# A change to a kernel

A Trainium2 kernel in raw Bass. Each change is traced through the code before it is run; then its result is given, and at the end why.

## The inputs

The reference program's inputs, by name, type and shape:

~~~text
x: float32 [1, 2048, 256]
ctx_2048: float32 [1, 1601, 512]
mask_S_fk1: float32 [2048]
mask_S_fk0: float32 [2048]
L0_xattn_Wq: float32 [256, 1024]
L0_xattn_Wk: float32 [512, 1024]
L0_xattn_Wv: float32 [512, 1024]
L0_xattn_Wo: float32 [1024, 256]
L0_xattn_bo: float32 [256]
L0_xattn_token_indices_A: int32 [2]
L0_xattn_token_indices_B: int32 [2]
L1_xattn_wq: float32 [256, 256]
L1_xattn_wk: float32 [512, 64]
L1_xattn_wv: float32 [512, 64]
L1_xattn_wo: float32 [256, 256]
L1_xattn_norm_w: float32 [256]
L2_xattn_Wq: float32 [256, 1024]
L2_xattn_Wk: float32 [512, 1024]
L2_xattn_Wv: float32 [512, 1024]
L2_xattn_Wo: float32 [1024, 256]
L2_xattn_bo: float32 [256]
L2_xattn_token_indices_A: int32 [2]
L2_xattn_token_indices_B: int32 [2]
L3_xattn_Wq: float32 [256, 1024]
L3_xattn_Wk: float32 [512, 1024]
L3_xattn_Wv: float32 [512, 1024]
L3_xattn_Wo: float32 [1024, 256]
L3_xattn_bo: float32 [256]
L3_xattn_token_indices_A: int32 [2]
L3_xattn_token_indices_B: int32 [2]
~~~

## The kernel

This version passes the check below. Parts that the changes do not touch are left out, as marked.

~~~python
from contextlib import ExitStack
import numpy as np
import concourse.bass as bass
from concourse import mybir
from concourse.alu_op_type import AluOpType as ALU
F32 = mybir.dt.float32
F32R = mybir.dt.float32r
I32 = mybir.dt.int32
ACT = mybir.ActivationFunctionType
AX = mybir.AxisListType
P128 = 128
BIG, HEADS, D = 3, 16, 64
GROUPS, D1 = 4, 16
ROUNDS = HEADS // GROUPS
NQ, NK, C, CC = 2048, 1601, 256, 512
PAIRS = HEADS // 2
QT, KT = NQ // P128, -(-NK // P128)
KREST = NK - (KT - 1) * P128
KP = NK + 1
KCH = [(0, 402), (402, 400), (802, 400), (1202, 400)]
TOK = 10
JQ = NQ // 512
CT, CCT = C // P128, CC // P128
NP = 6
STEPS = 2 * KT
UNITS = 2 * STEPS
SUNITS = QT * len(KCH)
SUPPRESS, SCALE, EPS = 20.0, 0.125, 1e-5
NROWS = 5
NONE = 4096
SCALE1 = D1 ** -0.5
QD = 32
MROW = 3 * QD + D1
GUNITS = KT * JQ
GSTEPS = range(1, KT - 1)
def s_units(step):
    first, steps = 2, STEPS - 2
    if step < first:
        return range(0)
    a, b = step - first, step - first + 1
    return range(a * SUNITS // steps, b * SUNITS // steps)
def adds(alone):
    owner = {}
    for u in range(UNITS):
        t, jj = u // 2 % KT, u % 2
        if t > 0:
            busy = u > 2 * KT and 3 <= t <= 8
            owner[u] = "dve" if jj == 1 and t >= 2 and (alone or t % 2 == 0 and not busy) else "pool"
    at = {u: UNITS if u == max(v for v in owner if owner[v] == e) else u + 1 for u, e in owner.items()}
    return owner, at
def g_s_units(t):
    if t not in GSTEPS:
        return []
    a = t - GSTEPS.start
    return list(range(a * SUNITS // len(GSTEPS), (a + 1) * SUNITS // len(GSTEPS)))
def number(eng, v):
    return v if isinstance(v, int) else eng.snap(v)
def words(ap):
    return ap.bitcast(F32)
def rows_of(t):
    return KREST if t == KT - 1 else P128
class Pair:
    def __init__(self, eng, n, start, ahead=()):
        self.eng, self.n, self.start, self.made = eng, n, start, {}
        self.ahead = {(m, c): number(eng, n * m + c) for m, c in ahead}
    def wait(self, sem, per_pair, plus):
        plus += self.start.get(sem.name, 0)
        if (per_pair, plus) in self.ahead:
            self.eng.wait_ge(sem, self.ahead[per_pair, plus])
            return
        if per_pair not in self.made:
            self.made[per_pair] = number(self.eng, self.n * per_pair)
        self.eng.wait_ge(sem, self.made[per_pair] + plus)
def attention_layers(nc, a):
    with ExitStack() as ctx:
        def sb(name, shape, dt=F32):
            return ctx.enter_context(nc.sbuf_tensor(name, shape, dt))
        start = {}
        def sem(name):
            return ctx.enter_context(nc.semaphore(name))
        def from_one(name):
            start[name] = 1
            return sem(name)
        ctxT = sb("ctxT", [128, CCT, KP])
        xacc = sb("xacc", [128, CT, NQ])
        xq = sb("xq", [128, CT, NQ])
        ident = sb("ident", [128, 128])
        ones = sb("ones", [128, 128])
        wk = sb("wk", [128, CCT, 128])
        wv = sb("wv", [128, CCT, 128])
        wq = sb("wq", [128, CT, 128])
        wo = sb("wo", [128, C])
        rawK = sb("rawK", [128, KP])
        rawQ = sb("rawQ", [128, NQ])
        rawV = sb("rawV", [128, NK])
        V = sb("V", [128, KT, 128])
        Q1 = [sb(f"Q1_{b}", [128, NQ], F32R) for b in range(2)]
        Q2 = [sb(f"Q2_{b}", [128, NQ], F32R) for b in range(2)]
        K1 = [sb(f"K1_{b}", [128, KP], F32R) for b in range(2)]
        K2 = [sb(f"K2_{b}", [128, KP], F32R) for b in range(2)]
        KS = [sb(f"KS_{b}", [128, KP], F32R) for b in range(2)]
        P = sb("P", [128, NP, 512])
        acc = sb("acc", [128, 2, 2, 512])
        Oraw = sb("Oraw", [128, 2, 512])
        R = sb("R", [128, 512])
        On = sb("On", [128, NQ])
        mpart = sb("mpart", [128, QT, len(KCH)])
        negm = sb("negm", [128, QT])
        mrow = sb("mrow", [QT, 128], F32R)
        tok_i = sb("tok_i", [NROWS, 4], I32)
        tok = sb("tok", [NROWS, 8])
        first_row = sb("first_row", [NROWS, 1])
        nw = sb("nw", [128, CT])
        bo = sb("bo", [128, CT])
        sel = sb("sel", [128, 128])
        KG = [K1[0], K1[1], K2[0], K2[1]]
        gwk, gwv = (rawK[:, i * CCT * 128:(i + 1) * CCT * 128].rearrange("p (t m) -> p t m", m=128) for i in range(2))
        gwq = rawK[:, 2 * CCT * 128:(2 * CCT + CT) * 128].rearrange("p (t m) -> p t m", m=128)
        gwo = rawK[:, (2 * CCT + CT) * 128:(2 * CCT + CT) * 128 + C]
# ... lines 120 to 122 left out
        PG = [P[:, i, :] for i in range(NP)] + [acc[:, i // 2, i % 2, :] for i in range(3)]
        Z = acc[:, 1, 1, :]
        ST = [ctx.enter_context(nc.psum_tensor(f"ST{i}", [128, 512], F32)) for i in range(4)]
        SS = [ctx.enter_context(nc.psum_tensor(f"SS{i}", [128, 512], F32)) for i in range(2)]
        OB = ctx.enter_context(nc.psum_tensor("OB", [128, 512], F32))
        ZB = ctx.enter_context(nc.psum_tensor("ZB", [128, 512], F32))
        GB = [SS[0], SS[1], OB, ZB]
        GS = [SS[0], SS[1], ZB]
# ... lines 131 to 148 left out
        act_kq = sem("act_kq")
# ... lines 150 to 155 left out
        act_hi = sem("act_hi")
        d_hi = [sem("d_hi_even"), sem("d_hi_odd")]
        dve_lo = sem("dve_lo")
# ... lines 159 to 173 left out
        dve_on = from_one("dve_on")
# ... lines 175 to 197 left out
        gpool_on = sem("gpool_on")
        def add_unit(eng, name, pr, g, u, alone):
            owner, at = adds(alone)
            if owner.get(u) != name:
                return
            t, out, done = u // 2 % KT, acc[0:rows_of(u // 2 % KT), u // (2 * KT), u % 2, :], acc_sem[name]
            raised = at[u] - max([at[v] for v in owner if owner[v] == name and v < u], default=0)
            pr.wait(act_p, 2 * UNITS, g * UNITS + u + 1)
            if t == 1:
                pr.wait(pe_z, 4, 2 * g)
                eng.tensor_tensor(out, P[:, (u - 2) % NP, :], P[:, u % NP, :], ALU.add).then_inc(done, raised)
            else:
                pr.wait(acc_sem[owner[u - 2]], 2 * UNITS, g * UNITS + at[u - 2])
                eng.tensor_tensor(out, out, P[0:rows_of(t), u % NP, :], ALU.add).then_inc(done, raised)
        def wait_added(pr, g, u, alone):
            owner, at = adds(alone)
            u = u + 2 if u // 2 % KT == 0 else u
            pr.wait(acc_sem[owner[u]], 2 * UNITS, g * UNITS + at[u])
        block = ctx.enter_context(nc.Block())
        x_land = [rawQ[:, :].rearrange("p (t c) -> p t c", c=C), On[:, :].rearrange("p (t c) -> p t c", c=C)]
        ctx_land = [P[:, i, :] for i in range(6)] + [acc[:, i // 2, i % 2, :] for i in range(4)] \
            + [Oraw[:, i, :] for i in range(2)] + [R[0:KREST, :]]
        XH = QT // 2
        x_out = xq[:, :, :].rearrange("p a b -> p (a b)").rearrange("p (t c) -> p t c", c=C)
        @block.sync
        def _(sp):
# ... lines 224 to 238 left out
            for b in range(2):
                o = 64 * (1 - b)
                for r in range(4):
                    sp.dma_start(words(Q2[b][o + 1 + r:o + 2 + r, :]), words(Q1[r % 2][r // 2:r // 2 + 1, :])).then_inc(d_biasrow, 16)
            sp.wait_ge(d_biasrow, 128)
            def load_kq(n):
                sp.dma_start(wk[:, :, :], a["wk"][n, :, :, :]).then_inc(d_wkq, 16)
                sp.dma_start(wq[:, :, :], a["wq"][n, :, :, :]).then_inc(d_wkq, 16)
            def max_row(b, pr, g):
                pr.wait(dve_mrow, 2, g + 1)
                o = 64 * (1 - b)
                sp.dma_start(words(Q2[b][o:o + 1, :]).rearrange("o (t p) -> o t p", p=128), words(mrow[:, :])).then_inc(d_m, 16)
            def copy_hi(pr, g):
                b = g % 2
                own, other = slice(64 * b, 64 * b + 64), slice(64 * (1 - b), 64 * (1 - b) + 64)
                pr.wait(act_hi, 4, 2 * g + 1)
                sp.dma_start(words(KS[b][own, :]), words(K1[b][own, :])).then_inc(d_hi[b], 16)
                sp.dma_start(words(K1[b][other, :]), words(K1[b][own, :])).then_inc(d_hi[b], 16)
                pr.wait(act_hi, 4, 2 * g + 2)
                sp.dma_start(words(Q2[b][own, :]), words(Q1[b][own, :])).then_inc(d_hi[b], 16)
            def pair(l, p, last):
                n = number(sp, l * PAIRS + p)
                n1, n2 = number(sp, n + 1), number(sp, n + 2)
                pr = Pair(sp, n, start, [(2, 3), (8, 9)] + ([] if last else [(8, 16), (2, 4), (4, 8)]))
                max_row(1, pr, 1)
                if not last:
                    copy_hi(pr, 2)
                    pr.wait(pe_kq, 8, 16)
                    load_kq(n2)
                    max_row(0, pr, 2)
                    copy_hi(pr, 3)
                    pr.wait(pe_v, 4, 8)
                    sp.dma_start(wv[:, :, :], a["wv"][n2, :, :, :]).then_inc(d_wv, 16)
                pr.wait(pe_o, 8, 8)
                sp.dma_start(wo[:, :], a["wo"][n1, :, :]).then_inc(d_wo, 16)
            def big_layer(l):
                n0 = number(sp, l * PAIRS)
                n1 = number(sp, n0 + 1)
                written, rows_made = number(sp, l * (8 * PAIRS) + 1), number(sp, l * TOK + TOK)
                pr = Pair(sp, n0, start, [(8, 8), (4, 4), (2, 2)])
                sp.wait_ge(pe_o, written)
                sp.dma_start(rawK[0:NROWS, :], a["key"][:, :]).then_inc(d_layer, 16)
                sp.dma_start(tok_i[:, :], a["tok"][l, :, :]).then_inc(d_layer, 16)
                sp.dma_start(bo[:, :], a["bo"][l, :, :]).then_inc(d_layer, 16)
                sp.wait_ge(dve_tok, rows_made)
                for b in range(2):
                    o = 64 * (1 - b)
                    sp.dma_start(words(K2[b][o:o + NROWS, :]), words(K1[1][0:NROWS, :])).then_inc(d_ext, 16)
                    sp.dma_start(words(KS[b][o + 1:o + NROWS, :]), words(K1[1][1:NROWS, :])).then_inc(d_ext, 16)
                copy_hi(pr, 0)
                pr.wait(pe_kq, 8, 8)
                load_kq(n1)
                pr.wait(pe_v, 4, 4)
                sp.dma_start(wv[:, :, :], a["wv"][n1, :, :, :]).then_inc(d_wv, 16)
                copy_hi(pr, 1)
                max_row(0, pr, 0)
                with sp.Fori(0, PAIRS - 1) as p:
                    pair(l, p, False)
                pair(l, PAIRS - 1, True)
            def stack(to, hi, lo, order, done):
                for i, part in enumerate(order):
                    rows = QD if i < 3 else D1
                    src = (hi, lo)[part]
                    sp.dma_start(words(to[i * QD:i * QD + rows, :]), src[0:rows, :]).then_inc(done, 16)
            def group_q(pr, h):
                g = h % GROUPS
                if g == 0:
                    pr.wait(gdve_q, 4, 4 * (h // GROUPS + 1))
                elif h >= 2:
                    pr.wait(gpe_st, GROUPS * GUNITS, (h - 1) * GUNITS)
                q = slice(g * QD, g * QD + QD)
                stack(Q1[h % 2], words(Q4hi[q, :]), words(Q4lo[q, :]), (0, 1, 0, 1), gd_q)
            def group_max(pr, h):
                pr.wait(gdve_mrow, GROUPS, h + 1)
                sp.dma_start(words(Q1[h % 2][MROW:MROW + 1, :]).rearrange("o (t p) -> o t p", p=128),
                             words(mrow[:, :])).then_inc(gd_m, 16)
# ... lines 315 to 374 left out
            def pair(n, last):
                pr = Pair(gp, n, start)
                for g in range(2):
                    for u in range(UNITS):
                        add_unit(gp, "pool", pr, g, u, last and g == 1)
            def big_layer(l):
                with gp.Fori(0, PAIRS - 1) as p:
                    pair(number(gp, l * PAIRS + p), False)
                pair(number(gp, l * PAIRS + PAIRS - 1), True)
            def group_divide(pr, h):
                g = h % GROUPS
                pr.wait(gdve_r, GROUPS, h + 1)
                if g == 0 and h > 0:
                    pr.wait(gpe_o, 8, 8 * (h // GROUPS))
                for j in range(JQ):
                    q = slice(j * QD, j * QD + QD)
                    gp.tensor_tensor(On[g * QD:g * QD + QD, j * 512:(j + 1) * 512], Oraw[q, h % 2, :], R[q, :],
                                     ALU.mult).then_inc(gpool_on, 1)
# ... lines 393 to 412 left out
        def _(pe):
# ... lines 414 to 434 left out
            NSET = QT // 2 + KT + 1
            def project_kq(pr, n, first_waits):
                pr.wait(d_wkq, 32, 32 * (n + 1))
                for i in range(8):
# ... lines 439 to 441 left out
                    else:
                        pr.wait(act_kq, 8, 8 * n + i - 3)
                    b = ST[i % 4]
                    if i < 4:
# ... lines 446 to 456 left out
            def project_v(pr, n, first_waits):
                pr.wait(d_wv, 16, 16 * (n + 1))
                for i, (o, w) in enumerate(KCH):
                    first_waits(i)
                    w = min(w, NK - o)
                    for ct in range(CCT):
                        last = pe.matmul(ST[i][:, 0:w], wv[:, ct, :], ctxT[:, ct, o:o + w],
                                         start=ct == 0, stop=ct == CCT - 1)
                    last.then_inc(pe_v, 1)
                    yield i
            def transpose_v(pr, n):
                for i in range(4):
                    pr.wait(act_vraw, 4, 4 * n + min(i + 2, 4))
                    for t in range(4 * i, min(4 * i + 4, KT)):
                        k, c = rows_of(t), t - 4 * i
                        last = pe.transpose(ST[i][0:k, c * 128:(c + 1) * 128], rawV[:, t * 128:t * 128 + k], ident[:, :])
                    last.then_inc(pe_vt, 1)
            def s_tile(pr, g, i):
                b = g % 2
                if i == 0:
                    pr.wait(d_hi[b], 48, 48 * (g // 2 + 1))
                    pr.wait(dve_mrow, 2, g)
                    pr.wait(dve_s, 2 * SUNITS, g * SUNITS)
                if i >= 2:
                    pr.wait(dve_s, 2 * SUNITS, g * SUNITS + i - 1)
                qt, (o, w) = i // len(KCH), KCH[i % len(KCH)]
                pe.matmul(SS[i % 2][:, 0:w], Q2[b][:, qt * 128:(qt + 1) * 128], KS[b][:, o:o + w],
                          start=True, stop=True).then_inc(pe_s, 1)
            def transpose_max(pr, g):
                pr.wait(dve_m, 2, g + 1)
                pe.transpose(SS[0][0:QT, 0:128], negm[:, :], ident[:, :]).then_inc(pe_m, 1)
            def sums(pr, g, c2, alone=False):
                for jj in range(2):
                    wait_added(pr, g, (c2 + 1) * 2 * KT - 2 + jj, alone)
                pr.wait(dve_r, 4, 2 * g + c2)
                for jj in range(2):
                    last = pe.matmul(ZB[64 * jj:64 * jj + 64, :], ones[:, 0:64], acc[:, c2, jj, :],
                                     start=True, stop=True)
                last.then_inc(pe_z, 1)
            def attend(pr, g, bank_free, other):
                b = g % 2
                def scores(s, jj):
                    c2, t = s // KT, s % KT
                    k, u, j = rows_of(t), 2 * s + jj, 2 * c2 + jj
                    if u >= 4:
                        pr.wait(act_p, 2 * UNITS, g * UNITS + u - 3)
                    else:
                        bank_free(u)
                    bank = ST[u % 4][0:k, :]
                    pe.matmul(bank, K1[b][:, t * 128:t * 128 + k], Q1[b][:, j * 512:(j + 1) * 512],
                              start=True, stop=False)
                    pe.matmul(bank, K2[b][:, t * 128:t * 128 + k], Q2[b][:, j * 512:(j + 1) * 512],
                              start=False, stop=True).then_inc(pe_st, 1)
                def s_next(tiles, last=False):
                    for i in tiles if last else tiles[:1]:
                        s_tile(pr, other, i)
                    return tiles[1:]
                pr.wait(dve_lo, 16, 8 * (g + 1))
                pr.wait(d_m, 32, 16 * (g + 1))
                for jj in range(2):
                    scores(0, jj)
                if g == 1:
                    sums(pr, 0, 1)
                for s in range(STEPS):
                    c2, t = s // KT, s % KT
                    k = rows_of(t)
                    tiles = [] if other is None else list(s_units(s))
                    for jj in range(2):
                        if s + 1 < STEPS:
                            scores(s + 1, jj)
                        tiles = s_next(tiles)
                    pr.wait(act_p, 2 * UNITS, g * UNITS + 2 * s + 2)
                    if t == 0:
                        pr.wait(act_o, 4, 2 * g + c2)
                    for jj in range(2):
                        last = pe.matmul(OB[64 * jj:64 * jj + 64, :], V[0:k, t, 64 * b:64 * b + 64],
                                         P[0:k, (2 * s + jj) % NP, :], start=t == 0, stop=t == KT - 1)
                    last.then_inc(pe_pv, 1)
                    s_next(tiles, last=True)
                    if s == KT + 3:
                        sums(pr, g, 0, other is None)
            def output(pr, bank_free):
                pr.wait(d_wo, 16, 16)
                pr.wait(dve_on, 8, 8)
                for i in range(CT * JQ):
                    ct, j = i // JQ, i % JQ
                    if i >= 4:
                        pr.wait(dve_x, 8, i - 3)
                    else:
                        bank_free(i)
                    pe.matmul(ST[i % 4][:, :], wo[:, ct * 128:(ct + 1) * 128], On[:, j * 512:(j + 1) * 512],
                              start=True, stop=True).then_inc(pe_o, 1)
            def pair(l, p, last):
                pr = Pair(pe, number(pe, l * PAIRS + p), start)
                pr.wait(act_v, 4, 4)
                attend(pr, 0, lambda u: pr.wait(dve_x, 8, u - 3), 1)
                if last:
                    transpose_max(pr, 1)
                    attend(pr, 1, lambda u: None, None)
                    sums(pr, 1, 1, True)
                    output(pr, lambda i: pr.wait(act_p, 2 * UNITS, 2 * UNITS) if i == 0 else None)
                else:
                    for i in project_kq(pr, 1, lambda: pr.wait(act_p, 2 * UNITS, UNITS)):
                        if i == 0:
                            transpose_max(pr, 1)
                    attend(pr, 1, lambda u: pr.wait(act_kq, 8, 13 + u), 2)
                    for i in project_v(pr, 1, lambda i: pr.wait(act_p, 2 * UNITS, 2 * UNITS) if i == 0 else None):
                        if i == 0:
                            transpose_max(pr, 2)
                            sums(pr, 1, 1)
                    transpose_v(pr, 1)
                    output(pr, lambda i: pr.wait(act_v, 4, 5 + i))
            def big_layer(l):
                pe.wait_ge(act_set, NSET)
                pe.wait_ge(dve_x, number(pe, l * (8 * PAIRS) + start["dve_x"]))
                pr = Pair(pe, number(pe, l * PAIRS), start)
                for i in project_kq(pr, 0, lambda: None):
                    if i == 3:
                        pe.wait_ge(dve_xq, number(pe, l + 1))
                pe.wait_ge(d_ext, number(pe, l * 64 + 64))
                v = project_v(pr, 0, lambda i: pr.wait(act_kq, 8, 5 + i))
                for i in range(SUNITS):
                    s_tile(pr, 0, i)
                    if i % 8 == 7 and i < 40:
                        next(v, None)
                    if i == 47:
                        transpose_v(pr, 0)
                transpose_max(pr, 0)
                with pe.Fori(0, PAIRS - 1) as p:
                    pair(l, p, False)
                pair(l, PAIRS - 1, True)
            def group_project(pr, rnd):
                pr.wait(gd_wq, 16, 16 * (rnd + 1))
                for j in range(JQ):
                    for ct in range(CT):
                        last = pe.matmul(ST[j][:, :], gwq[:, ct, :], xq[:, ct, j * 512:(j + 1) * 512],
                                         start=ct == 0, stop=ct == CT - 1)
                    last.then_inc(gpe_q, 1)
            def group_s(pr, h, i):
# ... lines 596 to 599 left out
                if i >= len(GS):
                    pr.wait(gdve_s, GROUPS * SUNITS, h * SUNITS + i - len(GS) + 1)
                elif h > 0:
                    pr.wait(gdve_s, GROUPS * SUNITS, h * SUNITS)
                if i == 2 and h > 1:
                    pr.wait(gact_z, GROUPS, h - 1)
                qt, (o, w) = i // len(KCH), KCH[i % len(KCH)]
                pe.matmul(GS[i % len(GS)][:, 0:w], Q1[h % 2][0:MROW, qt * 128:(qt + 1) * 128], KG[h % GROUPS][0:MROW, o:o + w],
                          start=True, stop=True).then_inc(gpe_s, 1)
            def group_transpose_max(pr, h):
                pr.wait(gdve_m, GROUPS, h + 1)
                pe.transpose(SS[0][0:QT, 0:128], negm[:, :], ident[:, :]).then_inc(gpe_m, 1)
            def group_sums(pr, h):
                pr.wait(gact_o, GROUPS, h + 1)
                if h > 0:
                    pr.wait(gact_z, GROUPS, h)
                pe.matmul(ZB[:, :], sel[:, :], Oraw[:, h % 2, :], start=True, stop=True).then_inc(gpe_z, 1)
            def group_attend(pr, h, other, bank_free=lambda j: None):
                g = h % GROUPS
                def scores(t, j):
                    k = rows_of(t)
                    if t > 0:
                        pr.wait(gact_p, GROUPS * GUNITS, h * GUNITS + JQ * (t - 1) + j + 1)
                    pe.matmul(ST[j][0:k, :], KG[g][0:MROW + 1, t * 128:t * 128 + k],
                              Q1[h % 2][0:MROW + 1, j * 512:(j + 1) * 512], start=True, stop=True).then_inc(gpe_st, 1)
                pr.wait(gd_m, GROUPS * 16, 16 * (h + 1))
                for j in range(JQ):
                    bank_free(j)
                    scores(0, j)
                for t in range(KT):
# ... lines 630 to 639 left out
                    tiles = tiles[1:]
                    pr.wait(gact_p, GROUPS * GUNITS, h * GUNITS + JQ * (t + 1))
                    if t == 0 and h > 0:
                        group_sums(pr, h - 1)
# ... lines 644 to 651 left out
            def group_output(pr):
                pr.wait(gd_wo, 16, 16)
                pr.wait(gpool_on, 4 * GROUPS, 4 * GROUPS)
                for i in range(CT * JQ):
                    ct, j = i // JQ, i % JQ
                    if i >= 4:
                        pr.wait(gdve_x, 8, i - 3)
                    pe.matmul(ST[i % 4][:, :], gwo[:, ct * 128:(ct + 1) * 128], On[:, j * 512:(j + 1) * 512],
                              start=True, stop=True).then_inc(gpe_o, 1)
                pr.wait(gdve_x, 8, 8)
            def all_p(pr, h):
                pr.wait(gact_p, GROUPS * GUNITS, (h + 1) * GUNITS)
# ... lines 664 to 721 left out
            for t in range(QT):
                if t >= 4:
                    pe.wait_ge(dve_out, t - 3)
                for ct in range(CT):
                    last = pe.transpose(ST[t % 4][:, ct * 128:(ct + 1) * 128], xacc[:, ct, t * 128:(t + 1) * 128],
                                        ident[:, :])
                last.then_inc(pe_out, 1)
        @block.scalar
        def _(act):
            act.sem_inc(act_o, 1)
            def copy(out, in_):
                return act.activation(out, in_, ACT.Copy)
            for i in range(QT // 2):
                act.wait_ge(pe_set, i + 1)
                copy(xacc[:, :, 2 * i * 128:(2 * i + 2) * 128].rearrange("p c (t q) -> p c t q", t=2),
                     ST[i % 4][:, :].rearrange("p (t c q) -> p c t q", t=2, c=2)).then_inc(act_set, 1)
            for t in range(KT):
                i = QT // 2 + t
                k = rows_of(t)
                act.wait_ge(pe_set, i + 1)
                copy(ctxT[:, :, t * 128:t * 128 + k],
                     ST[i % 4][:, :].rearrange("p (c k) -> p c k", c=CCT)[:, :, 0:k]).then_inc(act_set, 1)
            copy(ctxT[:, :, NK:KP], ST[(QT // 2 + KT - 1) % 4][:, :].rearrange("p (c k) -> p c k", c=CCT)
                 [:, :, KREST - 1:KREST]).then_inc(act_set, 1)
            def raw_kq(pr, n, which):
                for i in which:
                    pr.wait(pe_kq, 8, 8 * n + i + 1)
                    if i < 4:
                        o, w = KCH[i]
                        copy(rawK[:, o:o + w], ST[i % 4][:, 0:w]).then_inc(act_kq, 1)
                    else:
                        copy(rawQ[:, (i - 4) * 512:(i - 3) * 512], ST[i % 4][:, :]).then_inc(act_kq, 1)
            def hi(pr, g, dst, raw):
                own = slice(64 * (g % 2), 64 * (g % 2) + 64)
                copy(dst[g % 2][own, :], raw[own, :]).then_inc(act_hi, 1)
            def raw_v(pr, n):
                for i, (o, w) in enumerate(KCH):
                    w = min(w, NK - o)
                    pr.wait(pe_v, 4, 4 * n + i + 1)
                    copy(rawV[:, o:o + w], ST[i][:, 0:w]).then_inc(act_vraw, 1)
            def tiles_v(pr, n):
                for i in range(4):
                    pr.wait(pe_vt, 4, 4 * n + i + 1)
                    c = min(4, KT - 4 * i)
                    k = rows_of(4 * i + c - 1)
                    copy(V[0:k, 4 * i:4 * i + c, :], ST[i][0:k, 0:c * 128].rearrange("k (t d) -> k t d", d=128))\
                        .then_inc(act_v, 1)
            def take_o(pr, g, c2):
                pr.wait(pe_pv, 2 * STEPS, g * STEPS + (c2 + 1) * KT)
                pr.wait(dve_on, 8, 4 * g)
                copy(Oraw[:, c2, :], OB[:, :]).then_inc(act_o, 1)
            def attend(pr, g, alone):
                for s in range(STEPS):
                    k = rows_of(s % KT)
                    for jj in range(2):
                        u = 2 * s + jj
                        pr.wait(pe_st, 2 * UNITS, g * UNITS + u + 1)
                        v = u - NP
                        if v >= 0:
                            pr.wait(pe_pv, 2 * STEPS, g * STEPS + v // 2 + 1)
                            wait_added(pr, g, v, alone)
                        elif u == 0:
                            pr.wait(pe_pv, 2 * STEPS, g * STEPS)
                            for done in (pool_acc, dve_acc):
                                pr.wait(done, 2 * UNITS, g * UNITS)
                        act.activation(P[0:k, u % NP, :], ST[u % 4][0:k, :], ACT.Exp, scale=SCALE).then_inc(act_p, 1)
                    if s == KT:
                        take_o(pr, g, 0)
                take_o(pr, g, 1)
            def pair(l, p, last):
                pr = Pair(act, number(act, l * PAIRS + p), start)
                attend(pr, 0, False)
                if not last:
                    pr.wait(dve_lo, 16, 16)
                    raw_kq(pr, 1, range(0, 4))
                    pr.wait(pe_st, 2 * UNITS, UNITS)
                    pr.wait(act_kq, 8, 12)
                    hi(pr, 2, K1, rawK)
                    raw_kq(pr, 1, range(4, 8))
                    pr.wait(act_kq, 8, 16)
                    hi(pr, 2, Q1, rawQ)
                attend(pr, 1, last)
                if not last:
                    pr.wait(pe_st, 2 * UNITS, 2 * UNITS)
                    hi(pr, 3, K1, rawK)
                    raw_v(pr, 1)
                    hi(pr, 3, Q1, rawQ)
                    tiles_v(pr, 1)
            def big_layer(l):
                act.wait_ge(act_set, QT // 2 + KT + 1)
                act.wait_ge(dve_x, number(act, l * (8 * PAIRS) + start["dve_x"]))
                pr = Pair(act, number(act, l * PAIRS), start)
                act.wait_ge(dve_tok, number(act, l * TOK + TOK))
                raw_kq(pr, 0, range(0, 4))
                act.wait_ge(d_ext, number(act, l * 64 + 64))
                pr.wait(act_kq, 8, 4)
                hi(pr, 0, K1, rawK)
                raw_kq(pr, 0, range(4, 8))
                pr.wait(act_kq, 8, 8)
                hi(pr, 0, Q1, rawQ)
                raw_v(pr, 0)
                tiles_v(pr, 0)
                hi(pr, 1, K1, rawK)
                hi(pr, 1, Q1, rawQ)
                with act.Fori(0, PAIRS - 1) as p:
                    pair(l, p, False)
                pair(l, PAIRS - 1, True)
            def group_hi(pr, rnd):
                for j in range(JQ):
                    pr.wait(gpe_q, 4, 4 * rnd + j + 1)
                    if rnd > 0 and j == 0:
                        pr.wait(gd_q, GROUPS * 64, GROUPS * 64)
                    copy(Q4hi[:, j * 512:(j + 1) * 512], ST[j][:, :]).then_inc(gact_q, 1)
            def group_take_z(pr, h):
                pr.wait(gpe_z, GROUPS, h + 1)
                if h > 0:
                    pr.wait(gdve_r, GROUPS, h)
                copy(Z, ZB[:, :]).then_inc(gact_z, 1)
            def group_attend(pr, h):
                for t in range(KT):
                    k = rows_of(t)
                    for j in range(JQ):
                        u = JQ * t + j
                        pr.wait(gpe_st, GROUPS * GUNITS, h * GUNITS + u + 1)
                        if u >= len(PG) or h > 0:
                            v = max(u - len(PG), -1) + 1
                            pr.wait(gpe_pv, GROUPS * KT, h * KT + -(-v // JQ))
                        act.activation(PG[u % len(PG)][0:k, :], ST[j][0:k, :], ACT.Exp, scale=SCALE1)\
                            .then_inc(gact_p, 1)
                        if u == JQ and h > 0:
                            group_take_z(pr, h - 1)
                pr.wait(gpe_pv, GROUPS * KT, (h + 1) * KT)
                if h > 1:
                    pr.wait(gpool_on, 4 * GROUPS, 4 * (h - 1))
                elif h == 1:
                    pr.wait(gpe_z, GROUPS, 1)
                copy(Oraw[:, h % 2, :], OB[:, :]).then_inc(gact_o, 1)
            def group_layer():
                act.wait_ge(dve_x, 8 * PAIRS + start["dve_x"])
                for j in range(JQ):
                    if j >= 2:
                        act.wait_ge(pe_sq, j - 1)
                    for ct in range(CT):
                        last = act.activation(P[:, 2 * (j % 2) + ct, :], xacc[:, ct, j * 512:(j + 1) * 512], ACT.Square)
                    last.then_inc(act_sq, 1)
                act.wait_ge(pe_sq, JQ)
                for i, (o, w) in enumerate(KCH):
                    act.wait_ge(gpe_k, i + 1)
                    copy(K4hi[:, o:o + w], ST[i][:, 0:w]).then_inc(gact_k, 1)
                for i, (o, w) in enumerate(KCH):
                    w = min(w, NK - o)
                    act.wait_ge(gpe_v, i + 1)
                    copy(rawV[:, o:o + w], GB[i][:, 0:w]).then_inc(gact_vraw, 1)
                for i in range(4):
                    act.wait_ge(gpe_vt, i + 1)
                    c = min(4, KT - 4 * i)
                    k = rows_of(4 * i + c - 1)
                    copy(V[0:k, 4 * i:4 * i + c, :].rearrange("k t (g d) -> k t g d", g=GROUPS)[:, :, :, 0:D1],
                         GB[i][0:k, 0:c * 128].rearrange("k (t g d) -> k t g d", t=c, g=GROUPS)[:, :, :, 0:D1])\
                        .then_inc(gact_v, 1)
                act.wait_ge(dve_inv, JQ)
                act.activation(On[:, :], On[:, :], ACT.Sqrt).then_inc(act_rms, 1)
                pr = Pair(act, 0, start)
# ... lines 885 to 903 left out
        @block.vector
        def _(dve):
            for s in (dve_s, dve_mrow, dve_r, dve_x, dve_on, dve_m, dve_acc):
                dve.sem_inc(s, start[s.name])
            for b in range(2):
                o = 64 * (1 - b)
                for m in (Q2[b], K2[b], KS[b]):
                    dve.memset(words(m[o:o + 64, :]), 0.0).then_inc(dve_zero, 1)
            dve.wait_ge(d_m, 16)
            m = xq[0:2, 0, :]
            dve.tensor_scalar(m, m, -1.0, 1.0, ALU.mult, ALU.add).then_inc(dve_set, 1)
            dve.wait_ge(dve_set, 1)
            dve.tensor_scalar(m, m, -SUPPRESS / SCALE, None, ALU.mult).then_inc(dve_bias, 1)
            dve.wait_ge(dve_bias, 1)
            dve.tensor_copy(Q1[0][0:2, :], m).then_inc(dve_bias, 1)
            dve.wait_ge(dve_bias, 2)
            dve.tensor_tensor(Q1[1][0:2, :], m, Q1[0][0:2, :], ALU.subtract).then_inc(dve_bias, 1)
            dve.wait_ge(pool_set, 4)
            dve.tensor_scalar(first_row[:, :], tok[:, 7:8].bitcast(I32), 0.0, None, ALU.is_equal).then_inc(dve_set, 1)
            dve.wait_ge(d_biasrow, 128)
            def lo_part(pr, g, i):
                b = g % 2
                own, other = slice(64 * b, 64 * b + 64), slice(64 * (1 - b), 64 * (1 - b) + 64)
                pr.wait(act_hi, 4, 2 * g + 1 + i // 4)
                if i < 4:
                    c = slice(KCH[i][0], sum(KCH[i]))
                    ins = dve.tensor_tensor(K2[b][own, c], rawK[own, c], K1[b][own, c], ALU.subtract)
                else:
                    c = slice((i - 4) * 512, (i - 3) * 512)
                    ins = dve.tensor_tensor(Q1[b][other, c], rawQ[own, c], Q1[b][own, c], ALU.subtract)
                ins.then_inc(dve_lo, 1)
            def s_max(pr, g, i):
                w = KCH[i % len(KCH)][1]
                if i == 0:
                    pr.wait(dve_m, 2, g)
                pr.wait(pe_s, 2 * SUNITS, g * SUNITS + i + 1)
                dve.tensor_reduce(mpart[:, i // len(KCH), i % len(KCH):i % len(KCH) + 1], SS[i % 2][:, 0:w],
                                  AX.X, ALU.max).then_inc(dve_s, 1)
            def head_max(pr, g):
                pr.wait(dve_s, 2 * SUNITS, (g + 1) * SUNITS)
                dve.tensor_reduce(negm[:, :], mpart[:, :, :], AX.X, ALU.max, negate=True).then_inc(dve_m, 1)
            def max_row(pr, g):
                pr.wait(pe_m, 2, g + 1)
                pr.wait(d_m, 32, 16 * g)
                dve.tensor_copy(mrow[:, :], SS[0][0:QT, 0:128]).then_inc(dve_mrow, 1)
            def reciprocals(pr, g, c2, piece):
                q = slice(piece * 128, piece * 128 + 128)
                if piece == 0:
                    pr.wait(dve_on, 8, 4 * g + 2 * c2)
                    pr.wait(pe_z, 4, 2 * g + c2 + 1)
                ins = dve.reciprocal(R[:, q], ZB[:, q])
                if piece == 3:
                    ins.then_inc(dve_r, 1)
            def divide(pr, g, c2):
                b = g % 2
                pr.wait(dve_r, 4, 2 * g + c2 + 1)
                pr.wait(act_o, 4, 2 * g + c2 + 1)
                if g == 0 and c2 == 0:
                    pr.wait(pe_o, 8, 0)
                for jj in range(2):
                    j, r = 2 * c2 + jj, slice(64 * jj, 64 * jj + 64)
                    dve.tensor_tensor(On[64 * b:64 * b + 64, j * 512:(j + 1) * 512], Oraw[r, c2, :], R[r, :],
                                      ALU.mult).then_inc(dve_on, 1)
            def normalise(pr, g, c2):
                for piece in range(4):
                    reciprocals(pr, g, c2, piece)
                divide(pr, g, c2)
            def attend(pr, g, other):
                for s in range(STEPS):
                    if other is not None and 4 <= s < 12:
                        lo_part(pr, other, s - 4)
                    if other is not None:
                        for i in s_units(s):
                            s_max(pr, other, i)
                    for u in (2 * s, 2 * s + 1):
                        add_unit(dve, "dve", pr, g, u, other is None)
                    if KT + 4 <= s < KT + 8:
                        reciprocals(pr, g, 0, s - KT - 4)
                    if s == KT + 8:
                        divide(pr, g, 0)
            def add_output(pr):
                for i in range(CT * JQ):
                    ct, j = i // JQ, i % JQ
                    pr.wait(pe_o, 8, i + 1)
                    x = xacc[:, ct, j * 512:(j + 1) * 512]
                    dve.tensor_tensor(x, ST[i % 4][:, :], x, ALU.add).then_inc(dve_x, 1)
            def pair(l, p, last):
                pr = Pair(dve, number(dve, l * PAIRS + p), start)
                attend(pr, 0, 1)
                head_max(pr, 1)
                max_row(pr, 1)
                normalise(pr, 0, 1)
                attend(pr, 1, None if last else 2)
                if not last:
                    head_max(pr, 2)
                    max_row(pr, 2)
                normalise(pr, 1, 1)
                add_output(pr)
            dve.wait_ge(act_set, QT // 2 + KT + 1)
            def big_layer(l):
                dve.wait_ge(d_layer, number(dve, l * 48 + 48))
                steps = number(dve, l * TOK)
                def link(ins, k):
                    ins.then_inc(dve_tok, 1)
                    dve.wait_ge(dve_tok, steps + k)
                key, hit, hit2 = rawK[0:NROWS, :], rawQ[0:NROWS, 0:KP], On[0:NROWS, 0:KP]
                link(dve.tensor_copy(tok[:, 0:4], tok_i[:, :]), 1)
                link(dve.tensor_scalar(R[0:NROWS, 0:4], tok[:, 0:4], 0.0, float(NK), ALU.is_lt, ALU.mult), 2)
                link(dve.tensor_tensor(tok[:, 0:4], tok[:, 0:4], R[0:NROWS, 0:4], ALU.add), 3)
                link(dve.tensor_scalar(hit, key, tok[:, 2:3], None, ALU.is_equal), 4)
                link(dve.scalar_tensor_tensor(hit, key, tok[:, 3:4], hit, ALU.is_equal, ALU.max), 5)
                link(dve.tensor_scalar(hit, hit, -1.0, 1.0, ALU.mult, ALU.add), 6)
                link(dve.tensor_scalar(hit2, key, tok[:, 0:1], None, ALU.is_equal), 7)
                link(dve.scalar_tensor_tensor(hit2, key, tok[:, 1:2], hit2, ALU.is_equal, ALU.max), 8)
                link(dve.tensor_tensor(hit2, hit2, hit, ALU.mult), 9)
                link(dve.tensor_scalar(K1[1][0:NROWS, :], hit2, first_row[:, 0:1], None, ALU.add), TOK)
                dve.tensor_copy(xq[:, :, :], xacc[:, :, :]).then_inc(dve_xq, 1)
                dve.wait_ge(dve_xq, number(dve, l + 1))
                for ct in range(CT):
                    last = dve.tensor_scalar(xacc[:, ct, :], xacc[:, ct, :], bo[:, ct:ct + 1], None, ALU.add)
                last.then_inc(dve_bo, 1)
                dve.wait_ge(dve_bo, number(dve, l + 1))
                pr = Pair(dve, number(dve, l * PAIRS), start)
                for i in range(8):
                    lo_part(pr, 0, i)
                for i in range(SUNITS):
                    s_max(pr, 0, i)
                head_max(pr, 0)
                max_row(pr, 0)
                with dve.Fori(0, PAIRS - 1) as p:
                    pair(l, p, False)
                pair(l, PAIRS - 1, True)
            def group_lo(pr, rnd):
                for j in range(JQ):
                    q = slice(j * 512, (j + 1) * 512)
                    pr.wait(gact_q, 4, 4 * rnd + j + 1)
                    dve.tensor_tensor(Q4lo[:, q], ST[j][:, :], Q4hi[:, q], ALU.subtract).then_inc(gdve_q, 1)
            def group_s_max(pr, h, i):
                w = KCH[i % len(KCH)][1]
                if i == 0 and h > 0:
                    pr.wait(gdve_m, GROUPS, h)
                pr.wait(gpe_s, GROUPS * SUNITS, h * SUNITS + i + 1)
                dve.tensor_reduce(mpart[:, i // len(KCH), i % len(KCH):i % len(KCH) + 1], GS[i % len(GS)][:, 0:w],
                                  AX.X, ALU.max).then_inc(gdve_s, 1)
            def group_max(pr, h):
                pr.wait(gdve_s, GROUPS * SUNITS, (h + 1) * SUNITS)
                dve.tensor_reduce(negm[:, :], mpart[:, :, :], AX.X, ALU.max, negate=True).then_inc(gdve_m, 1)
                pr.wait(gpe_m, GROUPS, h + 1)
                if h > 0:
                    pr.wait(gd_m, 16 * GROUPS, 16 * h)
                dve.tensor_copy(mrow[:, :], SS[0][0:QT, 0:128]).then_inc(gdve_mrow, 1)
            def group_reciprocals(pr, h, piece):
                q = slice(piece * 128, piece * 128 + 128)
                if piece == 0:
                    pr.wait(gact_z, GROUPS, h + 1)
                    if h > 0:
                        pr.wait(gpool_on, 4 * GROUPS, 4 * h)
                ins = dve.reciprocal(R[:, q], Z[:, q])
                if piece == 3:
                    ins.then_inc(gdve_r, 1)
            def group_attend(pr, h, other):
                for t in range(KT):
                    for i in g_s_units(t) if other else []:
                        group_s_max(pr, h + 1, i)
                    if h > 0 and t < 4:
                        group_reciprocals(pr, h - 1, t)
                if other:
                    group_max(pr, h + 1)
            def group_add(pr):
                for i in range(CT * JQ):
                    ct, j = i // JQ, i % JQ
                    pr.wait(gpe_o, 8, i + 1)
                    x = xacc[:, ct, j * 512:(j + 1) * 512]
                    dve.tensor_tensor(x, ST[i % 4][:, :], x, ALU.add).then_inc(gdve_x, 1)
            def group_layer():
                for j in range(GROUPS):
# ... lines 1080 to 1085 left out
                for j in range(JQ):
                    q = slice(j * 512, (j + 1) * 512)
                    dve.wait_ge(dve_var, j + 1)
                    dve.reciprocal(On[:, q], rawQ[:, q]).then_inc(dve_inv, 1)
                    o, w = KCH[j]
                    dve.wait_ge(gact_k, j + 1)
                    dve.tensor_tensor(K4lo[:, o:o + w], ST[j][:, 0:w], K4hi[:, o:o + w], ALU.subtract).then_inc(gdve_k, 1)
                dve.wait_ge(act_rms, 1)
                dve.wait_ge(gd_load, 48)
# ... lines 1095 to 1123 left out
            for t in range(QT):
                dve.wait_ge(pe_out, t + 1)
                dve.tensor_copy(x_out[:, t, :], ST[t % 4][:, 0:C]).then_inc(dve_out, 1)
def kernel(**inp):
    import concourse.bacc as bacc
# ... lines 1129 to 1137 left out
    for l, k in enumerate(big):
# ... lines 1139 to 1143 left out
        A, B = np.asarray(inp[k + "token_indices_A"]), np.asarray(inp[k + "token_indices_B"])
# ... lines 1145 to 1147 left out
    def quadrants(w):
        out = np.zeros((w.shape[0], GROUPS, QD), f)
        out[:, :, :D1] = w
        return np.ascontiguousarray(out.reshape(-1, P128, GROUPS * QD).transpose(1, 0, 2))
# ... lines 1152 to 1155 left out
    def columns(w, n):
        w = w.reshape(BIG, n, P128, PAIRS, 2 * D).transpose(0, 3, 2, 1, 4).reshape(BIG * PAIRS, P128, n, 2 * D)
        return np.ascontiguousarray(np.concatenate([w, w[:1]]))
    def vectors(v):
        return np.ascontiguousarray(v.reshape(BIG, CT, P128).transpose(0, 2, 1))
    wo = wo.reshape(BIG * PAIRS, 2 * D, C)
    arrays = {
# ... lines 1163 to 1172 left out
        "key": np.tile(np.minimum(np.arange(KP), NK - 1).astype(f), (NROWS, 1)),
    }
    nc = bacc.Bacc("TRN2", target_bir_lowering=False, num_devices=1)
    aps = {k: nc.dram_tensor(f"in_{k}", v.shape, mybir.dt.from_np(v.dtype), kind="ExternalInput").ap()
           for k, v in arrays.items()}
    aps["out"] = nc.dram_tensor("out", (NQ, C), F32, kind="ExternalOutput").ap()
# ... lines 1179 to 1182 left out
~~~

## The check

Each version is built for the chip and then run in the instruction-level simulator with its race detector on. The run must end, and the outputs must be finite and agree with the reference within bounds. A version can fail by a data race, a semaphore race, a deadlock, NaN or inf, wrong values, a read of memory that it has not written, or a refusal by the build. The simulator fills memory that was never written with NaN and refuses most reads of bytes that still belong to an earlier tile. The race detector takes semaphore waits and drains, with what follows from them, as order. Queue order serves between TensorE's matmuls and transposes, except in the row-tile case below; on another engine it does not order a compute instruction's write after an earlier compute instruction's read, whatever the distance. It also counts as data races, when nothing orders them, two engines on one PSUM bank and 32-partition quadrant, reads included; two matmuls from different row tiles of one tiling mode into one bank and quadrant; and two Pool instructions in which different Q7 cores both read or both write the same 16 partitions, the cores being counted from each operand's start partition. A wait on an engine's compute instruction covers its earlier compute instructions. Most reads of SBUF or PSUM bytes last written under another tensor's name are refused, padding included.

## Change 1, to the kernel above

~~~diff
--- before.py
+++ after.py
@@ -44,8 +44,7 @@
     for u in range(UNITS):
         t, jj = u // 2 % KT, u % 2
         if t > 0:
-            busy = u > 2 * KT and 3 <= t <= 8
-            owner[u] = "dve" if jj == 1 and t >= 2 and (alone or t % 2 == 0 and not busy) else "pool"
+            owner[u] = "dve" if jj == 1 and t >= 2 and (alone or t % 4 == 0) else "pool"
     at = {u: UNITS if u == max(v for v in owner if owner[v] == e) else u + 1 for u, e in owner.items()}
     return owner, at
 def g_s_units(t):
@@ -537,9 +536,10 @@
                         sums(pr, g, 0, other is None)
             def output(pr, bank_free):
                 pr.wait(d_wo, 16, 16)
-                pr.wait(dve_on, 8, 8)
                 for i in range(CT * JQ):
-                    ct, j = i // JQ, i % JQ
+                    ct, j = i % CT, i // CT
+                    if i % CT == 0:
+                        pr.wait(dve_on, 8, max(6, 5 + j))
                     if i >= 4:
                         pr.wait(dve_x, 8, i - 3)
                     else:
@@ -743,17 +743,17 @@
                      ST[i % 4][:, :].rearrange("p (c k) -> p c k", c=CCT)[:, :, 0:k]).then_inc(act_set, 1)
             copy(ctxT[:, :, NK:KP], ST[(QT // 2 + KT - 1) % 4][:, :].rearrange("p (c k) -> p c k", c=CCT)
                  [:, :, KREST - 1:KREST]).then_inc(act_set, 1)
-            def raw_kq(pr, n, which):
+            def take_kq(pr, n, which):
+                own = slice(0, 64)
                 for i in which:
                     pr.wait(pe_kq, 8, 8 * n + i + 1)
-                    if i < 4:
-                        o, w = KCH[i]
-                        copy(rawK[:, o:o + w], ST[i % 4][:, 0:w]).then_inc(act_kq, 1)
-                    else:
-                        copy(rawQ[:, (i - 4) * 512:(i - 3) * 512], ST[i % 4][:, :]).then_inc(act_kq, 1)
-            def hi(pr, g, dst, raw):
-                own = slice(64 * (g % 2), 64 * (g % 2) + 64)
-                copy(dst[g % 2][own, :], raw[own, :]).then_inc(act_hi, 1)
+                    raw, part, (o, w) = (rawK, K1[0], KCH[i]) if i < 4 else (rawQ, Q1[0], ((i - 4) * 512, 512))
+                    ins = copy(part[own, o:o + w], ST[i % 4][own, 0:w])
+                    if i % 4 == 3:
+                        ins.then_inc(act_hi, 1)
+                    copy(raw[:, o:o + w], ST[i % 4][:, 0:w]).then_inc(act_kq, 1)
+            def odd_hi(dst, raw):
+                copy(dst[1][64:128, :], raw[64:128, :]).then_inc(act_hi, 1)
             def raw_v(pr, n):
                 for i, (o, w) in enumerate(KCH):
                     w = min(w, NK - o)
@@ -793,36 +793,29 @@
                 attend(pr, 0, False)
                 if not last:
                     pr.wait(dve_lo, 16, 16)
-                    raw_kq(pr, 1, range(0, 4))
                     pr.wait(pe_st, 2 * UNITS, UNITS)
-                    pr.wait(act_kq, 8, 12)
-                    hi(pr, 2, K1, rawK)
-                    raw_kq(pr, 1, range(4, 8))
-                    pr.wait(act_kq, 8, 16)
-                    hi(pr, 2, Q1, rawQ)
+                    take_kq(pr, 1, range(0, 8))
                 attend(pr, 1, last)
                 if not last:
                     pr.wait(pe_st, 2 * UNITS, 2 * UNITS)
-                    hi(pr, 3, K1, rawK)
+                    pr.wait(act_kq, 8, 16)
+                    odd_hi(K1, rawK)
                     raw_v(pr, 1)
-                    hi(pr, 3, Q1, rawQ)
+                    odd_hi(Q1, rawQ)
                     tiles_v(pr, 1)
             def big_layer(l):
                 act.wait_ge(act_set, QT // 2 + KT + 1)
                 act.wait_ge(dve_x, number(act, l * (8 * PAIRS) + start["dve_x"]))
                 pr = Pair(act, number(act, l * PAIRS), start)
                 act.wait_ge(dve_tok, number(act, l * TOK + TOK))
-                raw_kq(pr, 0, range(0, 4))
+                take_kq(pr, 0, range(0, 4))
                 act.wait_ge(d_ext, number(act, l * 64 + 64))
-                pr.wait(act_kq, 8, 4)
-                hi(pr, 0, K1, rawK)
-                raw_kq(pr, 0, range(4, 8))
-                pr.wait(act_kq, 8, 8)
-                hi(pr, 0, Q1, rawQ)
+                take_kq(pr, 0, range(4, 8))
                 raw_v(pr, 0)
                 tiles_v(pr, 0)
-                hi(pr, 1, K1, rawK)
-                hi(pr, 1, Q1, rawQ)
+                pr.wait(act_kq, 8, 8)
+                odd_hi(K1, rawK)
+                odd_hi(Q1, rawQ)
                 with act.Fori(0, PAIRS - 1) as p:
                     pair(l, p, False)
                 pair(l, PAIRS - 1, True)
@@ -925,6 +918,7 @@
                 b = g % 2
                 own, other = slice(64 * b, 64 * b + 64), slice(64 * (1 - b), 64 * (1 - b) + 64)
                 pr.wait(act_hi, 4, 2 * g + 1 + i // 4)
+                pr.wait(act_kq, 8, 8 * (g // 2) + 4 * (i // 4 + 1))
                 if i < 4:
                     c = slice(KCH[i][0], sum(KCH[i]))
                     ins = dve.tensor_tensor(K2[b][own, c], rawK[own, c], K1[b][own, c], ALU.subtract)
@@ -946,27 +940,27 @@
                 pr.wait(pe_m, 2, g + 1)
                 pr.wait(d_m, 32, 16 * g)
                 dve.tensor_copy(mrow[:, :], SS[0][0:QT, 0:128]).then_inc(dve_mrow, 1)
-            def reciprocals(pr, g, c2, piece):
-                q = slice(piece * 128, piece * 128 + 128)
+            def reciprocals(pr, g, c2, piece, pieces=8):
+                w = 512 // pieces
+                q = slice(piece * w, piece * w + w)
                 if piece == 0:
                     pr.wait(dve_on, 8, 4 * g + 2 * c2)
                     pr.wait(pe_z, 4, 2 * g + c2 + 1)
                 ins = dve.reciprocal(R[:, q], ZB[:, q])
-                if piece == 3:
+                if piece == pieces - 1:
                     ins.then_inc(dve_r, 1)
-            def divide(pr, g, c2):
+            def divide(pr, g, c2, chunks=(0, 1)):
                 b = g % 2
                 pr.wait(dve_r, 4, 2 * g + c2 + 1)
                 pr.wait(act_o, 4, 2 * g + c2 + 1)
                 if g == 0 and c2 == 0:
                     pr.wait(pe_o, 8, 0)
-                for jj in range(2):
+                for jj in chunks:
                     j, r = 2 * c2 + jj, slice(64 * jj, 64 * jj + 64)
                     dve.tensor_tensor(On[64 * b:64 * b + 64, j * 512:(j + 1) * 512], Oraw[r, c2, :], R[r, :],
                                       ALU.mult).then_inc(dve_on, 1)
             def normalise(pr, g, c2):
-                for piece in range(4):
-                    reciprocals(pr, g, c2, piece)
+                reciprocals(pr, g, c2, 0, 1)
                 divide(pr, g, c2)
             def attend(pr, g, other):
                 for s in range(STEPS):
@@ -977,13 +971,13 @@
                             s_max(pr, other, i)
                     for u in (2 * s, 2 * s + 1):
                         add_unit(dve, "dve", pr, g, u, other is None)
-                    if KT + 4 <= s < KT + 8:
-                        reciprocals(pr, g, 0, s - KT - 4)
-                    if s == KT + 8:
-                        divide(pr, g, 0)
+                    if KT + 3 <= s < KT + 11:
+                        reciprocals(pr, g, 0, s - KT - 3)
+                    elif s >= KT + 11:
+                        divide(pr, g, 0, (s - KT - 11,))
             def add_output(pr):
                 for i in range(CT * JQ):
-                    ct, j = i // JQ, i % JQ
+                    ct, j = i % CT, i // CT
                     pr.wait(pe_o, 8, i + 1)
                     x = xacc[:, ct, j * 512:(j + 1) * 512]
                     dve.tensor_tensor(x, ST[i % 4][:, :], x, ALU.add).then_inc(dve_x, 1)
~~~

### Trace

1. Hunks in order.
 - `adds`: the non-alone DVE share becomes jj == 1 with t % 4 == 0 and `busy` goes. Touches acc, P, pool_acc, dve_acc.
 - `output`: i maps to ct = i % 2, j = i // 2; the single dve_on wait of 8 becomes one per column, `max(6, 5 + j)`. Touches On, ST, pe_o.
 - `raw_kq`/`hi` become `take_kq`/`odd_hi`: the even head's K1[0]/Q1[0] rows 0..63 come straight from ST.
 - `pair` and `big_layer` on ACT: waits on pe_st, act_kq, d_ext move.
 - `lo_part`: a new act_kq wait.
 - `reciprocals`, `divide`, `normalise`: 8 pieces of 64 or 1 of 512; divide by chunk.
 - DVE `attend`: reciprocals at s = 16..23, divides at 24 and 25.
 - `add_output`: same new index map.

2. `adds`. KT = 13, STEPS = 26, UNITS = 52. DVE now owns t = 4, 8, 12 with jj = 1: u = 9, 17, 25, 35, 43, 51. Its `at` values are 10, 18, 26, 36, 44, 52; pool's last unit is 50, with at 52. `raised` sums to 52 on each engine, matching `2 * UNITS` per pair. Cross-engine order: pool u = 11 waits dve_acc for at[9] = 10; DVE u = 17 waits pool_acc for at[15] = 16. Slot reuse: ACT's u = 41 writes P slot 5, last read by u = 35, and `wait_added` waits owner[35] = dve at 36. All users compute the same table: `alone` is False for g = 0 everywhere, and for g = 1 is `last` on pool and ACT, `other is None` on PE and DVE. Consistent.

3. Can the earlier reciprocals deadlock? DVE at s = 16 waits pe_z from `sums(pr, g, 0, ...)`, which PE issues at s == KT + 3 = 16. Before it, PE issues scores(17) (act_p 32 and 33), step 16's S tiles, and the PV waiting act_p 34. s_units(16) is tiles 37, 38, 39; tile 39 needs s_max through 37, and DVE runs 37..39 in step 16 before reciprocals. ACT unit 33 needs P slot 27 released: `u + 2` = 29, t = 1, pool. Sums needs adds 24 and 25; DVE's 25 was in its step 12. In the alone case u = 33 is a DVE add issued before the reciprocals, and it depends on pool u = 31's alone counterpart, DVE's own 31, earlier still. No cycle.

4. Steps 17 and 21 add u = 35 and 43 between pieces. u = 35 waits act_p 36 and pool's at[33] = 34. ACT needs add 35 only at unit 41, so the PE cannot need it before step 19 or so, while DVE has reached it at step 17. Closes.

5. Pieces: 8 × 64 = 512, so the slices run 0..63 to 448..511 and dve_r rises on piece 7 at s = 23. `normalise` passes (0, 1): w = 512 and piece 0 is both first and last. ZB's next writer, `sums(g, 1)`, waits `dve_r, 4, 2 * g + c2`, thus after piece 7; PE and DVE do not meet in that bank. R's overwrite waits `dve_on, 8, 4 * g + 2 * c2`: for c2 = 1 that is both chunks of s = 24, 25.

6. Divide chunks: s = 24 gives (0,), s = 25 gives (1,), the last trip. Each waits dve_r and act_o again. `take_o(pr, g, 0)` runs after ACT's step 13, so act_o arrives. The next g's `take_o` waits dve_on 4g, four divides: two in attend, two in normalise. PE's `sums(pr, 0, 1)` needs dve_r from s = 23 of g = 0, and DVE gets there without PE passing that point: all scores of g = 0 have been issued and ACT can finish them.

7. `output`. Does any column read On too soon? dve_on per pair: g = 0 gives 1..4, g = 1 columns 0..3 give 5..8. Column j needs 5 + j. The waits are 6, 6, 7, 8. i = 2 (j = 1) waits 6, i = 4 waits 7, i = 6 waits 8. DVE writes columns 2 and 3 while PE may read 0 and 1: disjoint bytes. PE i = 4 also waits dve_x for add 0, which follows normalise(1, 1); that needs pe_z 4 from `sums(pr, 1, 1)`, issued before output in both branches. No cycle.

8. `add_output` uses the same ct, j as `output`, and ST[i % 4] still follows i. The next pair's bank_free `dve_x, u - 3` is by i too. On is rewritten after `pe_o, 8, 0`, raised by all eight matmuls; xacc's next update is behind PE's dve_x wait.

9. `take_kq` reads ST[i % 4] twice: part first, raw second with act_kq. project_kq's printed wait `act_kq, 8, 8 * n + i - 3` thus covers both reads, as a wait on an engine's compute instruction covers its earlier compute instructions. The Trainium skill's PSUM page allows ScalarE to read PSUM, and PE is in other banks. Columns: 402 + 3 × 400 = 1602 = KP; Q is 4 × 512. act_hi rises at i = 3 and 7, so 4n + 1 and 4n + 2, then `odd_hi` 3 and 4: copy_hi's 2g + 1 and 2g + 2 hold. The outputs are still float32r written by a Copy activation.

10. Are K1[0]/Q1[0] still being read when rewritten? In `pair`, `pe_st, 2 * UNITS, UNITS` now precedes all of take_kq, so PE's attend 0 is done. DVE's lo reads are behind `dve_lo, 16, 16`; that wait also covers the rawK/rawQ reads, and ACT's own odd_hi reads, since lo_part(1) waited act_hi for them. SP's copies out of K1[0]/Q1[0] raised d_hi, which PE's s_tile waited before those scores. Closed.

11. Does moving K1[0] before d_ext in `big_layer` race? The ext DMAs read K1[1] rows 0..4 and write K2/KS rows at o: for b = 0 rows 64..68, for b = 1 rows 0..4 of K2[1]/KS[1]. K1[0] rows 0..63 are not touched, nor are lo_part's K2[0] rows 0..63 or copy_hi's KS[0] rows 0..63. K1[1]'s overwrite by odd_hi and by copy_hi(1) stays behind ACT's d_ext wait. Q1[0] rows 0..1, the bias source, are written by i = 4..7, after d_ext; SP waited d_biasrow before those. For the layer after the group layer, `pe_kq` follows PE's group reads of KG[0]. Parts of project_kq and group_layer are left out; nothing printed there conflicts.

12. `lo_part`: act_hi may rise before the matching raw copy, so raw needs its own wait. `8 * (g // 2) + 4 * (i // 4 + 1)`: g = 0 gives 4, 8; g = 1 gives 4, 8; g = 2 gives 12, 16. Correct. odd_hi reads rawK after act_kq 16 in pair, 8 in big_layer. In `pair`, per-pair factor 8 is already used by DVE's Pair, so no further register value there.

13. Forecast: no fault found. The riskiest new access is lo_part's read of rawK/rawQ after an act_hi that precedes the raw copy; `pr.wait(act_kq, 8, 8 * (g // 2) + 4 * (i // 4 + 1))` closes it. Next is the early column read in output, closed by `max(6, 5 + j)`. What risk remains lies in left-out lines.

Verdict before the run: it passes the check (chance of passing: 88 in 100).

### Result

The version passed the check.

## Why change 1 passed

A near version failed with a data race:

~~~text
RaceCondition: Single-core race (core 0)
READ(rawK) without proper synchronization with prior op WRITE(rawK) which is Activation instruction #30, but this READ is only synchronized with Activation instructions through #29.
Prior Instruction I-10835 : ACT Activation out=[dt.float32@rawK_set+1202:[[1602, 128], [1, 400]]] in=[dt.float32@ST3_set:[[512, 128], [1, 400]], 0, 1, 0] func=ActivationFunctionType.Copy  update:S[act_kq]++1
Current Instruction I-15684 : DVE TensorTensor wait:S[act_hi]>=1 out=[dt.float32r@K2_0_set+1202:[[1602, 64], [1, 400]]] in=[dt.float32@rawK_set+1202:[[1602, 64], [1, 400]], dt.float32r@K1_0_set+1202:[[1602, 64], [1, 400]]] op=AluOpType.subtract  update:S[dve_lo]++1
~~~

From that version to this one:

~~~diff
--- before.py
+++ after.py
@@ -919,4 +919,5 @@
                 own, other = slice(64 * b, 64 * b + 64), slice(64 * (1 - b), 64 * (1 - b) + 64)
                 pr.wait(act_hi, 4, 2 * g + 1 + i // 4)
+                pr.wait(act_kq, 8, 8 * (g // 2) + 4 * (i // 4 + 1))
                 if i < 4:
                     c = slice(KCH[i][0], sum(KCH[i]))
~~~

The easiest place to break was the new order inside `take_kq`. The change makes the part copy of i = 3 raise `act_hi` before the raw copy `copy(raw[:, o:o + w], ST[i % 4][:, 0:w]).then_inc(act_kq, 1)` of the same i. In the earlier kernel `hi` followed every raw copy behind `pr.wait(act_kq, 8, 4)`, so `act_hi` covered them all. Now it covers only the raw copies of i = 0 to 2. `lo_part` reads both the part and rawK, so it needs `pr.wait(act_kq, 8, 8 * (g // 2) + 4 * (i // 4 + 1))`, which gives 4 for K and 8 for Q at g = 0.

The near version lacks only that line. Its message names the pair: I-10835 writes rawK from column 1202, the chunk (1202, 400) of i = 3, and raises `act_kq`. I-15684 is the DVE subtract on that chunk, waiting on `act_hi`>=1. It is ordered through Activation #29 (likely the part copy that carries `act_hi`), while the write is #30. The deciding rule is the check's: a wait on an engine's compute instruction covers its earlier compute instructions, hence not the next one. The rawQ case at i = 7 has the same shape and is not named in the message.

On a chip. No chip run of this version is shown, and a pass in the simulator leaves that open.

The trace in hindsight. The forecast was right, and step 12 decided it: it says `act_hi` may rise before the matching raw copy and closes that with the added `act_kq` wait, counts 4, 8, 12, 16 correct. Step 3 is false in "act_p 32 and 33": `g * UNITS + u - 3` at u = 34 and 35 gives 31 and 32; the conclusion of no cycle is unaffected. Step 10 says too much in "PE's attend 0 is done": `pe_st` at UNITS is raised by the last of the scores, and the PV matmuls of steps 24 and 25 come after them; in PE's attend K1[0] and Q1[0] are read by the scores alone, so its conclusion holds. Step 11's row ranges are exact for K2 only: `KS[b][o + 1:o + NROWS, :]` starts one row later, at 65 and 1, which changes nothing. Step 9 leans on the partly printed project_kq, and step 11 on unprinted group lines for the later layer. The pass settles, for the simulator, the doubts about early reciprocals, columnwise `output` and `take_kq` ahead of `d_ext`. The trace named no fault.

To carry over. When a semaphore increment moves to an earlier instruction on its engine, list every buffer its waiters read or overwrite, and check that each one's last write, and for an overwritten one or one in PSUM its last read too, is still at or before the increment or has its own wait.
